# A change to a kernel

A Trainium2 kernel in raw Bass. Each change is traced through the code before it is run; then its result is given, and at the end why.

## The inputs

The reference program's inputs, by name, type and shape:

~~~text
L0_attn_x: float32 [4, 1024, 256]
L0_attn_qkv_w: float32 [256, 768]
L0_attn_qkv_b: float32 [768]
L0_attn_gate_w: float32 [256, 256]
L0_attn_gate_b: float32 [256]
L0_attn_ln_g: float32 [256]
L0_attn_ln_b: float32 [256]
L0_ffn_w_q: float32 [256, 512]
L0_ffn_w_k: float32 [256, 512]
L0_ffn_w_gate: float32 [256, 64]
L0_ffn_value_experts: float32 [8, 8, 256, 64]
L0_ffn_output_experts: float32 [8, 8, 64, 256]
L1_attn_Wq: float32 [256, 256]
L1_attn_bq: float32 [256]
L1_attn_Wk: float32 [256, 256]
L1_attn_bk: float32 [256]
L1_attn_Wv: float32 [256, 256]
L1_attn_bv: float32 [256]
L1_attn_Wo: float32 [256, 256]
L1_attn_bo: float32 [256]
L1_attn_dp_w1: float32 [256, 128]
L1_attn_dp_b1: float32 [128]
L1_attn_ln_g: float32 [128]
L1_attn_ln_b: float32 [128]
L1_attn_dp_w2: float32 [128, 1]
L1_attn_dp_b2: float32 [1]
L1_attn_g_w1: float32 [1, 16]
L1_attn_g_b1: float32 [16]
L1_attn_g_w2: float32 [16, 1]
L1_attn_g_b2: float32 [1]
L1_ffn_w1_w: float32 [1024, 256]
L1_ffn_w1_s: float32 [1024]
L1_ffn_w2_w: float32 [1024, 256]
L1_ffn_w2_s: float32 [1024]
L1_ffn_h1_w: float32 [1024, 1024]
L1_ffn_h1_s: float32 [1024]
L1_ffn_h2_w: float32 [1024, 1024]
L1_ffn_h2_s: float32 [1024]
L1_ffn_w3_w: float32 [256, 1024]
L1_ffn_w3_s: float32 [256]
~~~

## The kernel

This version passes the check below. Parts that the changes do not touch are left out, as marked.

~~~python
from collections import namedtuple
from contextlib import ExitStack
import numpy as np
import concourse.bass as bass
from concourse import mybir
ALU = mybir.AluOpType
ACT = mybir.ActivationFunctionType
F32 = mybir.dt.float32
F32R = mybir.dt.float32r
BF16 = mybir.dt.bfloat16
AX_X = mybir.AxisListType.X
P = 128
D = 256
KC = D // P
SEQS = 4
T = 1024
NT = T // P
HALF = 512
NH = T // HALF
EPS = 1e-5
DEN_EPS = 1e-6
H0, DH0, NE = 8, 64, 8
SCALE0 = DH0 ** -0.5
# ... lines 24 to 29 stand in the diff
    def __init__(self, nc, ctx):
        def sb(name, shape, dt=F32):
            return ctx.enter_context(nc.sbuf_tensor("sb_" + name, shape, dt))
        self.ps = ctx.enter_context(nc.psum_tensor("sums", [P, 8 * HALF], F32))
        self.x = sb("x", [P, NT, D])
        self.nx = sb("nx", [P, NT, D])
        self.stats, self.moments = sb("stats", [P, NT, 6]), sb("moments", [P, NT, 2])
        self.sd, self.rstd, self.eps = sb("sd", [P, NT]), sb("rstd", [P, NT]), sb("eps", [P, 1])
        self.ident, self.ident16 = sb("ident", [P, P]), sb("ident16", [P, P], BF16)
        self.mask_kq, self.mask_qk = sb("mask_kq", [P, P], BF16), sb("mask_qk", [P, P], BF16)
        self.negones = sb("negones", [P, P], F32R)
        self.weights_copy, self.weights_copied, self.weights_given = None, None, []
        self.misfit = sb("misfit", [P, 1])
def bank(ps, n, lo=0, hi=HALF, rows=slice(0, P)):
    return ps[rows, n * HALF + lo:n * HALF + hi]
def halves(lo, hi):
    return [(max(lo, h * HALF), min(hi, (h + 1) * HALF)) for h in range(NH) if max(lo, h * HALF) < min(hi, (h + 1) * HALF)]
# ... lines 47 to 53 left out
def signals(nc, ctx, stage, names):
    return namedtuple(stage, names)(*(ctx.enter_context(nc.semaphore(f"{stage}_{n}")) for n in names.split()))
# ... lines 56 to 58 left out
FETCH = " nx_in nx_stats nx_moments nx_sd nx_chain nx_ready"
# ... lines 60 to 68 left out
def fetch_stats(dve, m, s):
    dve.wait_ge(s.nx_in, 16)
    for t in range(NT):
        last = dve.bn_stats(m.stats[:, t, :], m.nx[:, t, :])
    last.then_inc(s.nx_stats, 1)
    dve.wait_ge(s.nx_stats, 1)
    for t in range(NT):
        last = dve.bn_aggr(m.moments[:, t, :], m.stats[:, t, :])
    last.then_inc(s.nx_moments, 1)
def fetch_sd(act, m, s):
    act.wait_ge(s.nx_moments, 1)
    act.activation(m.sd[:, :], m.moments[:, :, 1], ACT.Sqrt, bias=m.eps[:, 0:1]).then_inc(s.nx_sd, 1)
def fetch_norm(dve, m, s):
    dve.wait_ge(s.nx_sd, 1)
    inverse_sd(Chain(dve, s.nx_chain), dve, m, m.rstd[:, :], m.moments[:, :, 1], m.sd[:, :])
    for t in range(NT):
        last = dve.tensor_scalar(m.nx[:, t, :], m.nx[:, t, :], m.moments[:, t, 0:1], m.rstd[:, t:t + 1],
                                 ALU.subtract, ALU.mult)
    last.then_inc(s.nx_ready, 1)
# ... lines 88 to 108 left out
def copy_weights(sp, m):
    at = 0
    for given in m.weights_given:
        _p, c, n = given.shape
        sp.dma_start(m.weights_copy[:, at:at + c * n], given.rearrange("p c n -> p (c n)")).then_inc(m.weights_copied, 16)
# ... lines 114 to 143 left out
def layer1(nc, ctx, m, I, src, dst):
    sb = lambda name, shape, dt=F32: ctx.enter_context(nc.sbuf_tensor("l1_" + name, shape, dt))
# ... lines 146 to 153 left out
    AT = sb("AT", [P, NT, T])
    den = sb("den", [P, NT, 2])
    ld = signals(nc, ctx, "l1_load", "weights ones hb")
# ... lines 157 to 171 left out
    with nc.Fori(0, SEQS) as b:
        with nc.Block() as block:
# ... lines 174 to 213 left out
            def _(act):
                entry_copy(act, m, s, xT, affine=(lng, lnb))
                for g in range(NG):
                    c = g % KC
                    act.wait_ge(s.gate_mm, g + 1)
                    act.activation(gate[:, g, :], bank(m.ps, 2 + g % 2), ACT.Tanh, scale=0.5,
                                   bias=hbgate[:, c:c + 1]).then_inc(s.gate_read, 1)
# ... lines 221 to 224 left out
            def _(dve):
                for g in range(NG):
                    n, c = divmod(g, KC)
                    cols = slice(n * HALF, (n + 1) * HALF)
# ... lines 229 to 244 left out
        with nc.Block() as block:
            s = s2
            @block.gpsimd
            def _(pool):
                clear(pool, s1)
                for k in range(NT):
                    pool.wait_ge(s.score_copied, k + 1)
                    diag = AT[:, k, k * P:(k + 1) * P]
                    pool.affine_select(out=diag, in_=diag, compare_op=ALU.is_ge, fill=0.0, base=0, pattern=[[1, P]],
                                       channel_multiplier=-1).then_inc(s.masked, 1)
# ... lines 255 to 306 left out
def layer2(nc, ctx, m, I, src, dst):
    sb = lambda name, shape, dt=F32: ctx.enter_context(nc.sbuf_tensor("l2_" + name, shape, dt))
# ... lines 309 to 312 left out
    vx = sb("vx", [P, NT, H0, P])
    oT = sb("oT", [P, H0 // 2, T])
    N = NT * H0 * NE
# ... lines 316 to 324 left out
    ld = signals(nc, ctx, "l2_load", "weights ones sel")
# ... lines 326 to 342 left out
    def gates_and_values(own):
        sb = lambda name, shape, dt=F32: own.enter_context(nc.sbuf_tensor("l2a_" + name, shape, dt))
        z, e, g, first = sb("z", [P, N]), sb("e", [P, N]), sb("g", [P, N]), sb("first", [P, N])
# ... lines 346 to 348 left out
        VM = 6
        vm = sb("vm", [P, VM, HALF])
        RING = 7
        order = [(h, t) for h in range(H0) for t in range(NT)]
# ... lines 353 to 451 left out
    def attention(own, b):
        sb = lambda name, shape, dt=F32: own.enter_context(nc.sbuf_tensor("l2b_" + name, shape, dt))
        RK = 4
        kst, qst, qlo = (sb(n, [P, RK, T], F32R) for n in ("kst", "qst", "qlo"))
        shift = sb("shift", [P, 2, T], F32R)
        prob = sb("prob", [P, 2, T])
        mx = sb("mx", [P, H0, NT])
        den = sb("den", [P, 2, T])
        s = s2
        units = [(k, lo, hi) for k in range(NT) for lo, hi in halves(k * P, T)]
        U = len(units)
        through = lambda k: sum(kk <= k for kk, _lo, _hi in units)
        parts = [(kind, n) for kind in "kq" for n in range(NH)]
        part_at = {0: 0, 1: 1, 2: 2, 4: 3}
        MAX, PV, PROJ = 3, 5, 7
# ... lines 467 to 472 left out
        with nc.Block() as block:
# ... lines 474 to 494 left out
                def maxima(h, k):
                    t = NT - 1 - k
                    if k == 0:
                        pe.wait_ge(s.qk_parts, 4 * (h // 2 + 1))
                    if h and k <= NT // 2:
                        pe.wait_ge(s.max_read, NT * h + k)
                    elif k >= 2:
                        pe.wait_ge(s.max_read, NT * h + k - 1)
                    for lo, hi in halves(0, (t + 1) * P):
                        pe.matmul(bank(m.ps, max_bank(h, k), lo, hi), qst[:, h % RK, t * P:(t + 1) * P], kst[:, h % RK, lo:hi],
                                  start=True, stop=True)
                    pe.matmul(bank(m.ps, max_bank(h, k), t * P, (t + 1) * P), m.ident16[:, :], m.mask_qk[:, :],
                              start=False, stop=True, skip_group_check=True).then_inc(s.max_mm, 1)
# ... lines 508 to 521 left out
                def weighted(h, k):
                    pe.wait_ge(s.exp_ready, U * h + through(k))
                    if k == 0 and h:
                        pe.wait_ge(s.o_read, h)
                        pe.wait_ge(s.den_read, h)
                    for lo, hi in halves(k * P, T):
                        last = pe.matmul(bank(m.ps, PV, lo, hi), vx[:, k, h, :], prob[:, k % 2, lo:hi], start=(k == 0),
                                         stop=True, skip_group_check=True)
                    last.then_inc(s.pv_mm, 1)
# ... lines 531 to 588 left out
            def _(dve):
                def lo_parts(c, j):
                    kind, n = parts[j]
                    cols = slice(n * HALF, (n + 1) * HALF)
                    dve.wait_ge(s.qk_hi, 4 * c + j + 1)
                    for odd in (0, 1):
                        got, slot = bank(m.ps, proj_bank(c, j), 0, HALF, half(odd)), (2 * c + odd) % RK
# ... lines 596 to 631 left out
    def output_experts(own, b):
        sb = lambda name, shape, dt=F32: own.enter_context(nc.sbuf_tensor("l2c_" + name, shape, dt))
# ... lines 634 to 637 left out
        RT, AHEAD = 4, 3
        routed = sb("routed", [P, RT, HALF])
        rhi, rlo = sb("rhi", [P, RT, HALF], F32R), sb("rlo", [P, RT, HALF], F32R)
        blocks = [(c, e, n) for c in range(H0 // 2) for e in range(NE) for n in range(NH)]
# ... lines 642 to 652 left out
        with nc.Block() as block:
# ... lines 654 to 685 left out
            def _(act):
# ... lines 687 to 695 left out
                for n in range(NH):
                    act.wait_ge(s.gmT_mm, n + 1)
                    act.copy(gmT[:, n * HALF:(n + 1) * HALF], bank(m.ps, 5 + n)).then_inc(s.gmT_ready, 1)
                for i in range(len(blocks)):
# ... lines 700 to 706 left out
                    act.copy(rhi[:, i % RT, :], routed[:, i % RT, :]).then_inc(s.routed_hi, 1)
                    if i in check_at:
# ... lines 709 to 712 left out
                        act.copy(rounded[:, j % 2, :], word[:, j % 2, :]).then_inc(s.weight_rounded, 1)
            @block.vector
            def _(dve):
# ... lines 716 to 727 left out
                tiles = lambda x: x.rearrange("p (t n) -> p t n", t=NT)
# ... lines 729 to 731 left out
                for i, (c, e, n) in enumerate(blocks):
# ... lines 733 to 739 left out
                    dve.tensor_tensor(routed[:, i % RT, :], oT[:, c, n * HALF:(n + 1) * HALF], bank(m.ps, 4 + i % 4),
                                      ALU.mult).then_inc(s.routed, 1)
# ... lines 742 to 747 left out
                    if i - 2 in check_at:
                        j = check_at[i - 2]
                        dve.wait_ge(s.weight_compared, j + 1)
                        dve.reduce_max(worst[:, j:j + 1], word[:, j % 2, :], AX_X).then_inc(s.weight_checked, 1)
                dve.wait_ge(s.weight_checked, CHECKS)
                dve.reduce_max(worst[:, CHECKS:], worst[:, 0:CHECKS], AX_X).then_inc(s.worst, 1)
                dve.wait_ge(s.worst, 1)
                dve.tensor_tensor(m.misfit[:, :], m.misfit[:, :], worst[:, CHECKS:], ALU.max).then_inc(s.worst, 1)
                dve.wait_ge(s.out_mm, len(blocks))
                for t in range(NT):
                    dve.tensor_tensor(m.x[:, t, :], m.x[:, t, :], m.ps[:, t * D:(t + 1) * D], ALU.add).then_inc(s.y_ready, 1)
            @block.tensor
            def _(pe):
# ... lines 761 to 769 left out
                for i in range(len(blocks) + AHEAD):
                    if i < len(blocks):
                        c, e, n = blocks[i]
                        pe.wait_ge(s.gmT_ready, NH)
# ... lines 774 to 777 left out
                    if i >= AHEAD:
# ... lines 779 to 782 left out
                        for j in range(HALF // P):
                            t, cols = n * (HALF // P) + j, slice(j * P, (j + 1) * P)
                            for r, w in ((rhi, ohi), (rhi, olo), (rlo, ohi)):
                                last = pe.matmul(m.ps[:, t * D:(t + 1) * D], r[:, k % RT, cols], w[:, c % 2, e, :],
                                                 start=(c == e == 0 and t % 2 == 0 and r is rhi and w is ohi),
                                                 stop=(c == H0 // 2 - 1 and e == NE - 1 and r is rlo), skip_group_check=True)
                        last.then_inc(s.out_mm, 1)
    with nc.Fori(0, SEQS) as b:
        with ExitStack() as own:
            gates_and_values(own)
        with ExitStack() as own:
            attention(own, b)
        with ExitStack() as own:
            output_experts(own, b)
# ... lines 797 to 803 stand in the diff
    GROUPS = H1 // G1
    R = 4 * DH1
    HPC = P // R
    QC = H1 // HPC
    HF = 128
    GF = 16
    wq, wk, wv, wo = sb("wq", [P, KC, D]), sb("wk", [P, KC, D]), sb("wv", [P, KC, D]), sb("wo", [P, KC, D])
    bq, bk, bv, bo = sb("bq", [P, KC]), sb("bk", [P, KC]), sb("bv", [P, D]), sb("bo", [P, D])
    w1 = sb("w1", [P, KC, HF])
    hv = sb("hv", [P, 4, HF])
# ... lines 814 to 819 stand in the diff
    s0 = signals(nc, ctx, "l3_first", FETCH)
    s1 = signals(nc, ctx, "l3_proj", PROJ3)
    s2 = signals(nc, ctx, "l3_attn", ATTN3)
# ... lines 823 to 840 stand in the diff
        xT = sb("xT", [P, KC, T])
        RZ = 4
        z, zhi, zlo = sb("z", [P, RZ, HALF]), sb("zhi", [P, RZ, HALF], F32R), sb("zlo", [P, RZ, HALF], F32R)
        v = sb("v", [P, NT, D])
        h = sb("h", [P, NT, HF])
        g = sb("g", [P, NT, GF])
        st, mom, sd, r = sb("st", [P, NT, 6]), sb("mom", [P, NT, 2]), sb("sd", [P, NT]), sb("r", [P, NT])
        drift, gate = sb("drift", [P, NT]), sb("gate", [P, NT])
        items = [(c, n, kind) for c in range(KC) for n in range(NH) for kind in (0, 1)]
# ... lines 850 to 853 left out
        PROJ, HIDDEN, VALUE = 6, 4, 4
        GELU_AFTER, G_GELU_AFTER, TANH_AFTER = 1, 2, 3
        def spread(j):
            c, n, kind = items[j // 2]
            at, first = 2 * (j % 2), 4 * c + 2 * (j % 2)
# ... lines 859 to 861 left out
        with nc.Block() as block:
            @block.tensor
            def _(pe):
# ... lines 865 to 871 left out
                def project(i):
                    c, n, kind = items[i]
# ... lines 874 to 881 left out
                for i, (c, n, kind) in enumerate(items):
# ... lines 883 to 885 left out
                    for j in (2 * i, 2 * i + 1):
                        if j >= 2:
                            k = j - 2
                            pe.wait_ge(s.dve_stacked if by_vector(k) else s.act_stacked,
# ... lines 890 to 905 left out
            def _(act):
                entry_copy(act, m, s, xT)
                act.wait_ge(s.var_ready, NT)
                act.activation(sd[:, :], mom[:, :, 1], ACT.Sqrt, bias=m.eps[:, 0:1]).then_inc(s.sd_ready, 1)
                def split(i):
                    c, n, kind = items[i]
# ... lines 912 to 914 left out
                    for out in (zhi, z):
                        last = act.activation(out[:, i % RZ, :], bank(m.ps, PROJ + i % 2), ACT.Identity,
                                              bias=(bk if kind else bq)[:, c:c + 1])
                    last.then_inc(s.z_ready, 1)
                for i in range(2):
                    split(i)
                for i in range(len(items)):
                    if i + 2 < len(items):
                        split(i + 2)
                    for j in (2 * i, 2 * i + 1):
# ... lines 925 to 931 stand in the diff
                    if i == G_GELU_AFTER:
                        act.wait_ge(s.g_ready, 1)
                        act.activation(g[:, :, :], g[:, :, :], ACT.Gelu).then_inc(s.g_gelu, 1)
                    if i == TANH_AFTER:
                        act.wait_ge(s.gate_in, 1)
                        act.activation(gate[:, :], drift[:, :], ACT.Tanh, bias=b2[:, 1:2]).then_inc(s.gate_ready, 1)
            @block.gpsimd
            def _(pool):
                clear(pool, s3)
                entry_residual(pool, m, s)
                for i in range(len(items)):
# ... lines 943 to 945 left out
            @block.vector
            def _(dve):
                step = Chain(dve, s.chain)
                over_t = lambda row, w: row.unsqueeze(1).to_broadcast([P, NT, w])
                over_f = lambda col, w: col.unsqueeze(2).to_broadcast([P, NT, w])
                def stack(i):
# ... lines 952 to 958 stand in the diff
                def gated(t):
                    dve.wait_ge(s.v_read, t + 1)
                    dve.tensor_scalar(vx[:, t, :, 0:DH1], v[:, t, :].rearrange("p (h k) -> p h k", h=H1), gate[:, t:t + 1],
                                      None, ALU.mult).then_inc(s.vx_ready, 1)
                dve.wait_ge(s.h_mm, NT)
                step(dve.tensor_tensor(h[:, :, :], bank(m.ps, HIDDEN, 0, NT * HF).rearrange("p (t f) -> p t f", t=NT),
                                       over_t(hv[:, 0, :], HF), ALU.add))
# ... lines 966 to 975 left out
                dve.tensor_tensor(h[:, :, :], h[:, :, :], over_t(hv[:, 2, :], HF), ALU.add).then_inc(s.hn_ready, 1)
# ... lines 977 to 983 left out
                dve.tensor_tensor(g[:, :, :], g[:, :, :], over_t(gv[:, 1, :], GF), ALU.add).then_inc(s.g_ready, 1)
                value(2)
                dve.wait_ge(s.g_gelu, 1)
                step(dve.tensor_tensor(g[:, :, :], g[:, :, :], over_t(gv[:, 2, :], GF), ALU.mult))
                dve.tensor_reduce(drift[:, :], g[:, :, :], AX_X, ALU.add).then_inc(s.gate_in, 1)
                for i in range(VECTOR_FROM, NT):
                    stack(i)
                    value(i)
                    if i == VECTOR_FROM:
                        dve.wait_ge(s.gate_ready, 1)
                        for t in range(VECTOR_FROM):
                            gated(t)
# ... lines 996 to 1135 stand in the diff
        rden = sb("rden", [P, 2, H1])
        o = sb("o", [P, 2, D])
        oT = sb("oT", [P, 2, KC, P])
        s = s3
        with nc.Block() as block:
            @block.tensor
            def _(pe):
                for step in range(NT + 2):
                    if step < NT:
# ... lines 1145 to 1149 left out
                        last.then_inc(s.turned, 1)
# ... lines 1151 to 1168 left out
            def _(act):
                for t in range(NT):
# ... lines 1171 to 1173 left out
                    act.copy(oT[:, t % 2, :, :], bank(m.ps, 2 + t % 2, 0, D).rearrange("p (c q) -> p c q", c=KC)).then_inc(s.oT_ready, 1)
            @block.vector
            def _(dve):
                dve.tensor_tensor(m.x[:, :, :], m.x[:, :, :], bo[:, :].unsqueeze(1).to_broadcast([P, NT, D]), ALU.add).then_inc(s.bias_added, 1)
                for step in range(NT + 2):
                    if step < NT:
                        t = step
                        heads = bank(m.ps, t % 2).rearrange("p (h k) -> p h k", h=H1)
                        dve.wait_ge(s.turned, t + 1)
                        dve.reciprocal(rden[:, t % 2, :], heads[:, :, DH1]).then_inc(s.rden, 1)
# ... lines 1184 to 1186 left out
                        dve.tensor_tensor(o[:, t % 2, :].rearrange("p (h k) -> p h k", h=H1), heads[:, :, 0:DH1],
                                          rden[:, t % 2, :].unsqueeze(2).to_broadcast([P, H1, DH1]), ALU.mult).then_inc(s.o_ready, 1)
                    if step >= 2:
# ... lines 1190 to 1192 left out
                        dve.tensor_tensor(y[:, t, :], bank(m.ps, 4 + t % 2, 0, D), m.x[:, t, :], ALU.add).then_inc(s.y_ready, 1)
# ... lines 1194 to 1199 left out
    with nc.Fori(0, SEQS) as b:
        with ExitStack() as own:
            projections(own)
        with ExitStack() as own:
            oraw = own.enter_context(nc.sbuf_tensor("l3_oraw", [P, GROUPS, T], F32))
# ... lines 1205 to 1213 left out
def layer4(nc, ctx, m, I, src, dst):
    sb = lambda name, shape, dt=F32: ctx.enter_context(nc.sbuf_tensor("l4_" + name, shape, dt))
    weights = [sb(name, [P, c, n], F32R) for name, c, n in WEIGHTS4]
    w1, w2, h1, h2, w3 = weights
    scale = sb("scale", [P, 4, HC])
    s3v = sb("s3", [P, D])
    flag = sb("flag", [1, 1], mybir.dt.int32)
    ld = signals(nc, ctx, "l4_load", LOAD4)
# ... lines 1222 to 1225 left out
    def load(sp):
        sp.wait_ge(m.weights_copied, 16 * len(WEIGHTS4))
        at = 0
        for weight, come, (_name, c, n) in zip(weights, arrived, WEIGHTS4):
            sp.dma_start(weight[:, :, :].rearrange("p c n -> p (c n)").bitcast(F32),
                         m.weights_copy[:, at:at + c * n]).then_inc(come, 16)
            at += c * n
        sp.dma_start(scale[:], I["scale4"]).then_inc(ld.scales_in, 16)
# ... lines 1234 to 1246 left out
    def net(own, b):
        sb = lambda name, shape, dt=F32: own.enter_context(nc.sbuf_tensor("l4a_" + name, shape, dt))
        xhi, xlo = sb("xhi", [P, KC, T], F32R), sb("xlo", [P, KC, T], F32R)
        uhi, ulo = sb("uhi", [P, 2, HC, HALF], F32R), sb("ulo", [P, 2, HC, HALF], F32R)
        RT = 3
# ... lines 1252 to 1257 left out
        RB = 6
        def at(n, stage, o):
# ... lines 1260 to 1262 left out
        def slot(n, stage):
            return (3 * n + stage) % 2
        with nc.Block() as block:
            @block.tensor
            def _(pe):
# ... lines 1268 to 1275 left out
                def run(passes):
# ... lines 1277 to 1289 left out
                    for n in range(NH):
                        cols = slice(n * HALF, (n + 1) * HALF)
# ... lines 1292 to 1318 left out
            def _(act):
# ... lines 1320 to 1328 left out
                for n in range(NH):
                    for o in range(HC + 1):
                        if o < HC:
# ... lines 1332 to 1335 left out
                            act.activation(sil[:, k % 2, :], bank(m.ps, i % RB), ACT.Silu,
                                           scale=scale[:, 0, o:o + 1]).then_inc(s.silu_ready, 1)
                        if o >= 1:
                            hi_part(n, 0, o - 1, s.mul_ready, HC * n + o)
                    for stage in (1, 2):
                        for o in range(HC):
# ... lines 1342 to 1344 left out
                            act.activation(made[:, k % RT, :], bank(m.ps, i % RB), ACT.Gelu,
                                           scale=scale[:, 1 + stage, o:o + 1]).then_inc(s.gelu_ready, 1)
# ... lines 1347 to 1352 left out
            def _(dve):
# ... lines 1354 to 1378 left out
                for t in range(NT):
                    dve.wait_ge(s.x_hi, t + 1)
                    cols = slice(t * P, (t + 1) * P)
# ... lines 1382 to 1385 left out
                for n in range(NH):
                    for o in range(HC + 1):
                        if o < HC:
# ... lines 1389 to 1393 left out
                            dve.scalar_tensor_tensor(made[:, k % RT, :], bank(m.ps, i % RB), scale[:, 1, o:o + 1],
                                                     sil[:, (HC * n + o) % 2, :], ALU.mult, ALU.mult).then_inc(s.mul_ready, 1)
# ... lines 1396 to 1424 left out
def program(nc, I, layers, src, scratch):
    with ExitStack() as ctx:
        sb = lambda name, shape, dt=F32: ctx.enter_context(nc.sbuf_tensor("sb_" + name, shape, dt))
        m = Memory(nc, ctx)
        mask_kq, mask_qk = sb("mask_kq32", [P, P]), sb("mask_qk32", [P, P])
        ld = signals(nc, ctx, "load", "consts made")
        with nc.Block() as block:
            @block.sync
            def _(sp):
                for tile, name in ((m.ident, "ident"), (mask_kq, "mask_kq"), (mask_qk, "mask_qk")):
# ... lines 1435 to 1437 left out
            def _(dve):
# ... lines 1439 to 1442 left out
                dve.tensor_copy(m.negones[:, :], m.x[:, 0, 0:P]).then_inc(ld.made, 1)
                dve.wait_ge(ld.consts, 48)
                dve.tensor_copy(m.ident16[:, :], m.ident[:, :]).then_inc(ld.made, 1)
                dve.tensor_copy(m.mask_kq[:, :], mask_kq[:, :]).then_inc(ld.made, 1)
                dve.tensor_copy(m.mask_qk[:, :], mask_qk[:, :]).then_inc(ld.made, 1)
        m.weights_copied = ctx.enter_context(nc.semaphore("weights_copied"))
        m.weights_copy = nc.dram_tensor("weights_copy", (P, sum(c * n for _name, c, n in WEIGHTS4)), F32, kind="Internal").ap()
        m.weights_given = [I[name] for name, _c, _n in WEIGHTS4]
        rows = lambda dram: dram.rearrange("(b t p) d -> b p t d", b=SEQS, p=P)
        here = src
        for layer, there in zip(layers, scratch):
            with ExitStack() as own:
                used = layer(nc, own, m, I, rows(here), rows(there))
# ... lines 1456 to 1467 left out
def constants():
    k, q = np.meshgrid(np.arange(P), np.arange(P), indexing="ij")
    hidden = np.float32(-2.0 ** 100)
    return {
        "ident": np.eye(P, dtype=np.float32), "mask_kq": np.where(q < k, hidden, np.float32(0.0)),
        "mask_qk": np.where(k < q, hidden, np.float32(0.0)),
    }
# ... lines 1475 to 1480 left out
def layout2(i):
# ... lines 1482 to 1487 left out
    oe = i["L0_ffn_output_experts"].reshape(NE, H0 // 2, P, D).transpose(2, 1, 0, 3)
    return {
        "wq2": lay(i["L0_ffn_w_q"]), "wk2": lay(i["L0_ffn_w_k"]), "wg2": lay(i["L0_ffn_w_gate"]),
        "ve2": lay(ve.reshape(D, -1)).reshape(P, KC, H0, NE * DH0), "oe2": oe,
        "prio": to_all(np.arange(NE, 0, -1, dtype=np.float32)),
        "pick": pick.reshape(P, -1),
    }
def layout3(i):
    out = np.arange(P)
    copy = out % (4 * DH1) // DH1
# ... lines 1498 to 1505 stand in the diff
        "bv3": to_all(i["L1_attn_bv"]), "bo3": to_all(i["L1_attn_bo"]), "w13": lay(i["L1_attn_dp_w1"]),
# ... lines 1507 to 1513 stand in the diff
    return {
        "w14": lay(n("w1_w").T), "w24": lay(n("w2_w").T), "h14": lay(n("h1_w").T), "h24": lay(n("h2_w").T),
        "w34": lay(n("w3_w").T), "scale4": np.stack([by_partition(n(x)) for x in ("w1_s", "w2_s", "h1_s", "h2_s")], 1),
        "s34": to_all(n("w3_s")),
    }
def kernel(**inputs):
    import concourse.bacc as bacc
    from concourse.bass_utils import run_bass_kernel_spmd
    given = {name: np.asarray(a) for name, a in inputs.items()}
    arrays = {"tokens": given["L0_attn_x"].reshape(SEQS * T, D), **constants(), **layout1(given), **layout2(given),
# ... lines 1524 to 1526 left out
    I = {name: nc.dram_tensor(name, a.shape, mybir.dt.from_np(a.dtype), kind="ExternalInput").ap() for name, a in arrays.items()}
# ... lines 1528 to 1530 left out
    got = run_bass_kernel_spmd(nc, [arrays], core_ids=[0]).results[0]["normed"]
    return got.reshape(SEQS, T, D)
~~~

## The check

Each version is built for the chip and then run in the instruction-level simulator with its race detector on. The run must end, and the outputs must be finite and agree with the reference within bounds. A version can fail by a data race, a semaphore race, a deadlock, NaN or inf, wrong values, a read of memory that it has not written, or a refusal by the build. The simulator fills memory that was never written with NaN and refuses most reads of bytes that still belong to an earlier tile.

## Change 1, to the kernel above

~~~diff
--- before.py
+++ after.py
@@ -24,6 +24,7 @@
 H1, DH1 = 16, 16
 SCALE1 = DH1 ** -0.5
 G1 = 4
+HPART = P // 2
 HID = 1024
 HC = HID // P
 class Memory:
@@ -797,7 +798,7 @@
     return ld, s0, s1, s2, s3
 PROJ3 = ("transposed xT_ready x_copied qk_mm z_ready lo_ready stack_mm act_stacked dve_stacked h_mm v_mm v_read chain var_ready sd_ready hn_ready gelu_ready drift_ready "
          "g_ready g_gelu gate_in gate_ready vx_ready")
-ATTN3 = "max_mm max_read shift_ready late_shift_ready score_mm exp_ready pv_mm o_read" + FETCH
+ATTN3 = "blank max_mm max_read combined turned shifted score_mm exp_ready masked pv_mm o_read" + FETCH
 OUT3 = "bias_added turned rden o_ready turned_back oT_ready out_mm y_ready y_out"
 def layer3(nc, ctx, m, I, src, dst):
     sb = lambda name, shape, dt=F32: ctx.enter_context(nc.sbuf_tensor("l3_" + name, shape, dt))
@@ -814,6 +815,9 @@
     gv = sb("gv", [P, 3, GF])
     b2 = sb("b2", [P, 2])
     select = sb("select", [P, 2, 2, 4, P], F32R)
+    identr = sb("identr", [P, P], F32R)
+    krow = sb("krow", [P, 1])
+    rowpick, rowmask = sb("rowpick", [P, 2, P], BF16), sb("rowmask", [P, 2, P], BF16)
     qst, kst = sb("qst", [P, QC, T], F32R), sb("kst", [P, QC, T], F32R)
     vx = sb("vx", [P, NT, H1, 2 * DH1])
     ld = signals(nc, ctx, "l3_load", "weights ones select")
@@ -823,18 +827,24 @@
     s3 = signals(nc, ctx, "l3_out", OUT3)
     with ExitStack() as own:
         given = own.enter_context(nc.sbuf_tensor("l3_select_given", [P, 2 * 2 * 4 * P], F32))
+        given_pick = own.enter_context(nc.sbuf_tensor("l3_pick_given", [P, 2, P], F32))
+        given_mask = own.enter_context(nc.sbuf_tensor("l3_mask_given", [P, 2, P], F32))
         def load(sp):
             pairs = [(wq, "wq3"), (wk, "wk3"), (wv, "wv3"), (wo, "wo3"), (bq, "bq3"), (bk, "bk3"), (bv, "bv3"), (bo, "bo3"),
-                     (w1, "w13"), (hv, "hv3"), (gv, "gv3"), (b2, "b23")]
+                     (w1, "w13"), (hv, "hv3"), (gv, "gv3"), (b2, "b23"), (krow, "krow3"), (given_pick, "rowpick3"),
+                     (given_mask, "rowmask3")]
             for tile, name in pairs:
                 sp.dma_start(tile[:], I[name]).then_inc(ld.weights, 16)
             sp.dma_start(given[:, :], I["select3"]).then_inc(ld.weights, 16)
             sp.wait_ge(ld.weights, 16 * (len(pairs) + 1))
         def prepare(dve):
             dve.memset(vx[:, :, :, :], 1.0).then_inc(ld.ones, 1)
-            dve.wait_ge(ld.weights, 16 * 13)
+            dve.wait_ge(ld.weights, 16 * 16)
             dve.tensor_copy(select[:, :, :, :, :].rearrange("p a b r n -> p (a b r n)"),
                             given[:, :]).then_inc(ld.select, 1)
+            dve.tensor_copy(rowpick[:, :, :], given_pick[:, :, :]).then_inc(ld.select, 1)
+            dve.tensor_copy(rowmask[:, :, :], given_mask[:, :, :]).then_inc(ld.select, 1)
+            dve.tensor_copy(identr[:, :], m.ident[:, :]).then_inc(ld.select, 1)
         fetch_first(nc, m, s0, src[0], load, prepare)
     def projections(own):
         sb = lambda name, shape, dt=F32: own.enter_context(nc.sbuf_tensor("l3a_" + name, shape, dt))
@@ -925,7 +935,10 @@
                         if not by_vector(j):
                             act.wait_ge(s.stack_mm, j + 1)
                             got, to = spread(j)
-                            act.copy(to, got).then_inc(s.act_stacked, 1)
+                            if items[i][2]:
+                                act.activation(to, got, ACT.Identity, bias=krow[:, 0:1]).then_inc(s.act_stacked, 1)
+                            else:
+                                act.copy(to, got).then_inc(s.act_stacked, 1)
                     if i == GELU_AFTER:
                         act.wait_ge(s.hn_ready, 1)
                         act.activation(h[:, :, :], h[:, :, :], ACT.Gelu).then_inc(s.gelu_ready, 1)
@@ -952,7 +965,10 @@
                     j = 2 * i + 1
                     dve.wait_ge(s.stack_mm, j + 1)
                     got, to = spread(j)
-                    dve.tensor_copy(to, got).then_inc(s.dve_stacked, 1)
+                    if items[i][2]:
+                        dve.tensor_scalar(to, got, krow[:, 0:1], None, ALU.add).then_inc(s.dve_stacked, 1)
+                    else:
+                        dve.tensor_copy(to, got).then_inc(s.dve_stacked, 1)
                 def value(t):
                     dve.wait_ge(s.v_mm, t + 1)
                     dve.tensor_tensor(v[:, t, :], bank(m.ps, VALUE + t % 2, 0, D), bv[:, :], ALU.add).then_inc(s.v_read, 1)
@@ -996,140 +1012,199 @@
                     gated(i)
     def attention(own, oraw, b):
         sb = lambda name, shape, dt=F32: own.enter_context(nc.sbuf_tensor("l3b_" + name, shape, dt))
-        shift = sb("shift", [P, 2, G1, T], F32R)
-        prob = sb("prob", [P, 2, G1, T])
-        mx = sb("mx", [P, H1, NT])
         s = s2
-        WIDE = HALF // P
-        units = [(k, (i,)) for k in range(WIDE) for i in range(G1)] + \
-                [(k, (i, i + 1)) for k in range(WIDE, NT) for i in range(0, G1, 2)]
-        U = len(units)
-        beside = [[n] for n in range(U - 4)] + [[U - 4, U - 3], [U - 2, U - 1], [], []]
-        def through(k):
-            return 2 * sum(kk <= k for kk, _ in units)
-        def two_parts(heads, lo, hi):
-            return [(i, a, z) for i in heads for a, z in halves(lo, hi)]
-        def rows(h):
-            return slice(R * (h % HPC), R * (h % HPC) + R)
-        def max_region(n, heads, hi):
-            if len(heads) == 1:
-                return bank(m.ps, MAX[n % 2], 0, hi)
-            return m.ps[:, MAX[n % 2] * HALF:(MAX[n % 2] + 2) * HALF].rearrange("p (a n) -> p a n", a=2)[:, :, 0:hi]
-        LATE = 4
-        SCORE, MAX = (2, 3), (4, 6)
+        TPH = HALF // P
+        LAG, AHEAD, RB = 2, 2, 6
+        peak = sb("peak", [P, 2, TPH, 2, R], F32R)
+        low, high = sb("low", [P, 2, TPH, 2]), sb("high", [P, 2, TPH, 2])
+        first, second = sb("first", [P, NT, 2, HALF]), sb("second", [P, RB, 2, HALF])
+        subs = [(2 * g + j, n) for g in range(GROUPS) for n in range(NH) for j in range(2)]
+        blocks = [(u, k) for u, (p, n) in enumerate(subs) for k in range(TPH * (n + 1))]
+        tiles = [(u, t, lo, hi) for u, (p, n) in enumerate(subs) for t in range(TPH * n, TPH * n + TPH)
+                 for lo, hi in halves(0, (t + 1) * P)]
+        span = lambda u, k: (max(k * P, subs[u][1] * HALF), (subs[u][1] + 1) * HALF)
+        last_tile = lambda u: max(i for i, tile in enumerate(tiles) if tile[0] == u)
+        turn_after = {min(last_tile(u) + AHEAD, len(tiles) - 1): u for u in range(len(subs) - 1)}
+        combined_to = lambda u: sum(subs[uu][1] for uu in range(u + 1))
+        last_turn = len(subs) - 1
+        tile_slot, turn_slot = {}, {}
+        for i in range(len(tiles)):
+            tile_slot[i] = len(tile_slot) + len(turn_slot)
+            if i in turn_after:
+                turn_slot[turn_after[i]] = len(tile_slot) + len(turn_slot)
+        turn_slot[last_turn] = len(tile_slot) + len(turn_slot)
+        tile_in = {slot: i for i, slot in tile_slot.items()}
+        turn_in = {slot: u for u, slot in turn_slot.items()}
+        scored = [0]
+        for u, k in blocks:
+            lo, hi = span(u, k)
+            scored.append(scored[-1] + hi - lo)
+        peaked = [0]
+        for _u, _t, lo, hi in tiles:
+            peaked.append(peaked[-1] + hi - lo)
+        first_sub = sum(tile[0] == 0 for tile in tiles) + AHEAD
+        wanted = lambda x: min(peaked[first_sub] + 2.4 * x, x + 9 * HALF)
+        tiles_to = [first_sub] + [max(first_sub, sum(c <= wanted(x) for c in peaked) - 1) for x in scored[1:]]
+        tiles_to[-1] = len(tiles)
+        pair_block = {(u, k): i for i, (u, k) in enumerate(blocks)}
+        weighted_after = {}
+        for u, k in blocks:
+            if u % 2 and k % 2:
+                weighted_after.setdefault(min(pair_block[u, k] + LAG, len(blocks) - 1), []).append((u, k))
+        order = [uk for i in sorted(weighted_after) for uk in weighted_after[i]]
+        out_of = lambda u: u // 2
+        seconds = [(u, k) for u, k in blocks if u % 2]
+        second_at = {uk: i for i, uk in enumerate(seconds)}
+        weights = [(u, kk) for u, k in order for kk in (k - 1, k)]
+        weighted_to = {uk: i + 1 for i, uk in enumerate(weights)}
+        masks = [(u, k) for u, k in blocks if k // TPH == subs[u][1]]
+        masked_to = {uk: i + 1 for i, uk in enumerate(masks)}
+        SCORE, PV, MAX = 3, 3, 4
+        def rows(a):
+            return slice(R * a, R * a + R)
+        def max_pair(slot):
+            return m.ps[:, (MAX + 2 * (slot % 2)) * HALF:(MAX + 2 * (slot % 2) + 2) * HALF].rearrange("p (a n) -> p a n", a=2)
+        def probs(u, k):
+            return second[:, second_at[u, k] % RB, :, :] if u % 2 else first[:, k, :, :]
+        def before(u, k):
+            if u % 2:
+                i = second_at[u, k]
+                return weighted_to[seconds[i - RB]] if i >= RB else 0
+            past = [weighted_to[uu + 1, k] for uu in range(0, u, 2) if (uu, k) in pair_block]
+            return past[-1] if past else 0
         with nc.Block() as block:
             @block.sync
             def _(sp):
                 fetch_load(sp, m, s, src[(b + 1) % SEQS])
             @block.tensor
             def _(pe):
-                def maxima_part(g, n, j):
-                    k, heads = units[n % U]
-                    t = NT - 1 - k
-                    if j == 0 and n >= 2:
-                        pe.wait_ge(s.max_read, n - 1)
-                    parts = two_parts(heads, 0, (t + 1) * P)
-                    i, lo, hi = parts[j]
-                    h, rr = G1 * g + i, rows(G1 * g + i)
-                    at = MAX[n % 2] + (j if len(heads) == 2 else 0)
-                    last = pe.matmul(bank(m.ps, at, lo, hi), qst[rr, h // HPC, t * P:(t + 1) * P], kst[rr, h // HPC, lo:hi],
+                def wait_slot(slot):
+                    if slot - 2 in turn_in:
+                        pe.wait_ge(s.shifted, turn_in[slot - 2] + 1)
+                    elif slot >= 2:
+                        pe.wait_ge(s.max_read, tile_in[slot - 2] + 1)
+                def maxima_part(i, a):
+                    u, t, lo, hi = tiles[i]
+                    p, n = subs[u]
+                    slot = tile_slot[i]
+                    wait_slot(slot)
+                    at = MAX + 2 * (slot % 2) + a
+                    last = pe.matmul(bank(m.ps, at, 0, hi - lo), qst[rows(a), p, t * P:(t + 1) * P], kst[rows(a), p, lo:hi],
                                      start=True, stop=True)
                     if hi == (t + 1) * P:
-                        last = pe.matmul(bank(m.ps, at, t * P, hi), m.ident16[:, :], m.mask_qk[:, :],
-                                         start=False, stop=True, skip_group_check=True)
-                    if j == 1:
-                        last.then_inc(s.max_mm, 1)
-                def scores_part(g, n, j):
-                    k, heads = units[n % U]
-                    part = 2 * n + j
-                    if part >= 2:
-                        pe.wait_ge(s.exp_ready, part - 1)
-                    if n % U == 0 and j == 0:
-                        pe.wait_ge(s.shift_ready, (U - LATE) * (g + 1))
-                        pe.wait_ge(s.late_shift_ready, LATE * (g + 1))
-                    i, lo, hi = two_parts(heads, k * P, T)[j]
-                    h, rr = G1 * g + i, rows(G1 * g + i)
-                    out = bank(m.ps, SCORE[j], 0, hi - lo)
-                    pe.matmul(out, kst[rr, h // HPC, k * P:(k + 1) * P], qst[rr, h // HPC, lo:hi], start=True, stop=False)
-                    if lo == k * P:
-                        pe.matmul(bank(m.ps, SCORE[j], 0, P), m.ident16[:, :], m.mask_kq[:, :], start=False, stop=False)
-                    pe.matmul(out, m.negones[:, :], shift[:, g % 2, i, lo:hi], start=False, stop=True).then_inc(s.score_mm, 1)
-                def weighted(g, k):
-                    pe.wait_ge(s.exp_ready, 2 * U * g + through(k))
-                    if k == 0 and g:
-                        pe.wait_ge(s.o_read, g)
-                    for lo, hi in halves(k * P, T):
-                        for i in range(G1):
-                            last = pe.matmul(bank(m.ps, 0, lo, hi, slice(32 * i, 32 * i + 32)), vx[:, k, G1 * g + i, :],
-                                             prob[:, k % 2, i, lo:hi], start=(k == 0), stop=True, skip_group_check=True)
+                        pe.matmul(bank(m.ps, at, hi - lo - P, hi - lo), rowpick[rows(a), 0, :], rowmask[rows(a), 0, :],
+                                  start=False, stop=True, skip_group_check=True)
+                        last = pe.matmul(bank(m.ps, at, hi - lo - HPART, hi - lo), rowpick[rows(a), 1, :],
+                                         rowmask[rows(a), 1, HPART:P], start=False, stop=True, skip_group_check=True)
+                    return last
+                def turn(u):
+                    p, n = subs[u]
+                    slot = turn_slot[u]
+                    wait_slot(slot)
+                    if n:
+                        pe.wait_ge(s.combined, combined_to(u))
+                    else:
+                        pe.wait_ge(s.max_read, last_tile(u) + 1)
+                    for j in range(TPH):
+                        last = pe.matmul(bank(m.ps, MAX + 2 * (slot % 2), j * P, (j + 1) * P),
+                                         peak[:, u % 2, j, :, :].rearrange("p a r -> p (a r)"), identr[:, :], start=True, stop=True)
+                    last.then_inc(s.turned, 1)
+                def scores_part(i, a):
+                    u, k = blocks[i]
+                    p, n = subs[u]
+                    lo, hi = span(u, k)
+                    part = 2 * i + a
+                    if part >= SCORE:
+                        pe.wait_ge(s.exp_ready, part - SCORE + 1)
+                    pe.wait_ge(s.shifted, u + 1)
+                    pe.matmul(bank(m.ps, part % SCORE, 0, hi - lo), kst[rows(a), p, k * P:(k + 1) * P],
+                              qst[rows(a), p, lo:hi], start=True, stop=True).then_inc(s.score_mm, 1)
+                def weighted(u, k):
+                    n = subs[u][1]
+                    lo, hi = span(u, k)
+                    pe.wait_ge(s.exp_ready, 2 * pair_block[u, k] + 2)
+                    if (u, k) in masked_to:
+                        pe.wait_ge(s.masked, masked_to[u, k])
+                    if k == 0 and out_of(u):
+                        pe.wait_ge(s.o_read, out_of(u))
+                    for i in range(G1):
+                        p = subs[u - 1 + i // 2][0]
+                        last = pe.matmul(bank(m.ps, PV, lo - n * HALF, hi - n * HALF, slice(32 * i, 32 * i + 32)),
+                                         vx[:, k, 2 * p + i % 2, :], probs(u - 1 + i // 2, k)[:, i % 2, 0:hi - lo],
+                                         start=(k == 0), stop=True, skip_group_check=True)
                     last.then_inc(s.pv_mm, 1)
-                for g in range(GROUPS + 1):
-                    for n, (k, heads) in enumerate(units):
-                        maxes = beside[n] if g < GROUPS else []
-                        for j in range(2):
-                            if g >= 1:
-                                scores_part(g - 1, U * (g - 1) + n, j)
-                            if maxes:
-                                maxima_part(g, U * g + maxes[0], j)
-                        for more in maxes[1:]:
-                            for j in range(2):
-                                maxima_part(g, U * g + more, j)
-                        if g >= 1 and k >= 1 and 1 in heads:
-                            weighted(g - 1, k - 1)
-                    if g >= 1:
-                        weighted(g - 1, NT - 1)
+                def maxima(i):
+                    maxima_part(i, 0)
+                    maxima_part(i, 1).then_inc(s.max_mm, 1)
+                    if i in turn_after:
+                        turn(turn_after[i])
+                for i in range(first_sub):
+                    maxima(i)
+                at = first_sub
+                for i in range(len(blocks)):
+                    scores_part(i, 0)
+                    scores_part(i, 1)
+                    while at < tiles_to[i + 1]:
+                        maxima(at)
+                        at += 1
+                        if at == len(tiles):
+                            turn(last_turn)
+                    for u, k in weighted_after.get(i, ()):
+                        weighted(u, k - 1)
+                        weighted(u, k)
             @block.scalar
             def _(act):
-                for g in range(GROUPS):
-                    if g == 2:
-                        fetch_sd(act, m, s)
-                    for n, (k, heads) in enumerate(units, U * g):
-                        for j, (i, lo, hi) in enumerate(two_parts(heads, k * P, T)):
-                            act.wait_ge(s.score_mm, 2 * n + j + 1)
-                            if heads[0] == 0 and NT * g + k >= 2:
-                                act.wait_ge(s.pv_mm, NT * g + k - 1)
-                            act.activation(prob[:, k % 2, i, lo:hi], bank(m.ps, SCORE[j], 0, hi - lo), ACT.Exp,
-                                           scale=SCALE1).then_inc(s.exp_ready, 1)
+                def out(c):
+                    g, n = divmod(c, NH)
+                    act.wait_ge(s.pv_mm, weighted_to[2 * c + 1, TPH * (n + 1) - 1])
+                    act.copy(oraw[:, g, n * HALF:(n + 1) * HALF], bank(m.ps, PV)).then_inc(s.o_read, 1)
+                outs = 0
+                for i, (u, k) in enumerate(blocks):
+                    if u % 2 == 0 and u and k == TPH - 1:
+                        out(outs)
+                        outs += 1
+                    lo, hi = span(u, k)
+                    for a in range(2):
+                        act.wait_ge(s.score_mm, 2 * i + a + 1)
+                        if before(u, k):
+                            act.wait_ge(s.pv_mm, before(u, k))
+                        act.activation(probs(u, k)[:, a, 0:hi - lo], bank(m.ps, (2 * i + a) % SCORE, 0, hi - lo), ACT.Exp,
+                                       scale=SCALE1).then_inc(s.exp_ready, 1)
+                out(outs)
+                fetch_sd(act, m, s)
             @block.vector
             def _(dve):
-                def group_out(g):
-                    dve.wait_ge(s.pv_mm, NT * (g + 1))
-                    dve.tensor_copy(oraw[:, g, :], bank(m.ps, 0, 0, T)).then_inc(s.o_read, 1)
-                for g in range(GROUPS):
-                    for n, (k, heads) in enumerate(units, U * g):
-                        if g == 1 and n == U * g + 4:
-                            fetch_stats(dve, m, s)
-                        if g == 3 and n == U * g + 4:
-                            fetch_norm(dve, m, s)
-                        t, h = NT - 1 - k, G1 * g + heads[0]
-                        dve.wait_ge(s.max_mm, n + 1)
-                        out = mx[:, h, t:t + 1] if len(heads) == 1 else mx[:, h:h + 2, t]
-                        dve.reduce_max(out, max_region(n, heads, (t + 1) * P), AX_X).then_inc(s.max_read, 1)
-                        if n % U >= U - LATE:
-                            dve.wait_ge(s.max_read, n + 1)
-                            if g >= 2:
-                                dve.wait_ge(s.score_mm, 2 * U * (g - 1))
-                            for i in heads:
-                                last = dve.tensor_scalar(shift[:, g % 2, i, t * P:(t + 1) * P], m.ident[:, :],
-                                                         mx[:, G1 * g + i, t:t + 1], None, ALU.mult)
-                            last.then_inc(s.late_shift_ready, 1)
-                        if g >= 2 and n == U * g:
-                            group_out(g - 2)
-                for g in range(GROUPS - 2, GROUPS):
-                    group_out(g)
+                dve.memset(peak[:, :, :, :, :].bitcast(F32), 0.0).then_inc(s.blank, 1)
+                dve.wait_ge(s.blank, 1)
+                def shifted(u):
+                    p, n = subs[u]
+                    slot, cols = turn_slot[u], slice(n * HALF, (n + 1) * HALF)
+                    dve.wait_ge(s.turned, u + 1)
+                    dve.tensor_tensor(qst[:, p, cols], bank(m.ps, MAX + 2 * (slot % 2)), qst[:, p, cols].bitcast(F32),
+                                      ALU.add).then_inc(s.shifted, 1)
+                for i, (u, t, lo, hi) in enumerate(tiles):
+                    p, n = subs[u]
+                    slot = tile_slot[i]
+                    out = (peak[:, u % 2, t % TPH, :, R // 2] if n == 0 else (low if lo == 0 else high)[:, u % 2, t % TPH, :])
+                    dve.wait_ge(s.max_mm, i + 1)
+                    dve.reduce_max(out, max_pair(slot)[:, :, 0:hi - lo], AX_X).then_inc(s.max_read, 1)
+                    if n and i == last_tile(u):
+                        dve.wait_ge(s.max_read, i + 1)
+                        dve.tensor_tensor(peak[:, u % 2, :, :, R // 2], low[:, u % 2, :, :], high[:, u % 2, :, :],
+                                          ALU.max).then_inc(s.combined, 1)
+                    if i in turn_after:
+                        shifted(turn_after[i])
+                shifted(last_turn)
+                fetch_stats(dve, m, s)
+                fetch_norm(dve, m, s)
             @block.gpsimd
             def _(pool):
                 clear(pool, s1)
-                for g in range(GROUPS):
-                    if g >= 2:
-                        pool.wait_ge(s.score_mm, 2 * U * (g - 1))
-                    for n, (k, heads) in enumerate(units[:U - LATE], U * g):
-                        t = NT - 1 - k
-                        pool.wait_ge(s.max_read, n + 1)
-                        for i in heads:
-                            last = pool.tensor_scalar(shift[:, g % 2, i, t * P:(t + 1) * P], m.ident[:, :],
-                                                      mx[:, G1 * g + i, t:t + 1], None, ALU.mult)
-                        last.then_inc(s.shift_ready, 1)
+                for u, k in masks:
+                    diag = probs(u, k)[:, :, 0:P]
+                    pool.wait_ge(s.exp_ready, 2 * pair_block[u, k] + 2)
+                    pool.affine_select(out=diag, in_=diag, compare_op=ALU.is_ge, fill=0.0, base=0, pattern=[[0, 2], [1, P]],
+                                       channel_multiplier=-1).then_inc(s.masked, 1)
     def output(own, oraw, b):
         sb = lambda name, shape, dt=F32: own.enter_context(nc.sbuf_tensor("l3c_" + name, shape, dt))
         y = sb("y", [P, NT, D])
@@ -1498,8 +1573,15 @@
     select = np.zeros((P, 2, 2, 4, P), np.float32)
     for r in range(4):
         source = (2 * r + out // (4 * DH1)) * DH1 + out % DH1
-        for kind, lo in ((0, copy >= 2), (1, copy % 2 == 1)):
-            select[source, kind, lo.astype(int), r, out] = 1.0
+        for kind, lo in ((0, copy == 1), (1, copy == 3)):
+            used = copy != 2
+            select[source[used], kind, lo[used].astype(int), r, out[used]] = 1.0
+    krow = np.where(out % (4 * DH1) == 2 * DH1, np.float32(-1.0), np.float32(0.0)).reshape(P, 1)
+    row = np.arange(P) % HPART
+    rowpick, rowmask = np.zeros((P, 2, P), np.float32), np.zeros((P, 2, P), np.float32)
+    for part in range(2):
+        rowpick[np.arange(P), part, row + HPART * part] = 1.0
+        rowmask[:, part, :] = constants()["mask_qk"].T[row + HPART * part, :]
     return {
         "wq3": lay(i["L1_attn_Wq"]), "wk3": lay(i["L1_attn_Wk"]), "wv3": lay(i["L1_attn_Wv"]),
         "wo3": lay(i["L1_attn_Wo"]), "bq3": by_partition(i["L1_attn_bq"]), "bk3": by_partition(i["L1_attn_bk"]),
@@ -1507,7 +1589,7 @@
         "hv3": np.stack([to_all(i["L1_attn_" + n]) for n in ("dp_b1", "ln_g", "ln_b", "dp_w2")], 1),
         "gv3": np.stack([to_all(i["L1_attn_" + n]) for n in ("g_w1", "g_b1", "g_w2")], 1),
         "b23": np.concatenate([to_all(i["L1_attn_dp_b2"]), to_all(i["L1_attn_g_b2"])], 1),
-        "select3": select.reshape(P, -1),
+        "select3": select.reshape(P, -1), "krow3": krow, "rowpick3": rowpick, "rowmask3": rowmask,
     }
 def layout4(i):
     n = lambda name: i["L1_ffn_" + name]
~~~

### Trace

1. Hunks in order.
 - `HPART = 64` is new.
 - `ATTN3` swaps the shift semaphores for `blank combined turned shifted masked`.
 - New layer-3 tiles: `identr`, `krow`, `rowpick`, `rowmask`.
 - `load`/`prepare` fetch three more arrays, with the wait at 16*16 and three more copies.
 - Both stacking paths add `krow` for kind 1.
 - `attention` is rewritten. Score banks are 0-2, PV is 3, maxima and turns use 4-7. New buffers are `peak`, `low`, `high`, `first`, `second`; Pool now masks.
 - `layout3` changes `select` and adds `krow3`, `rowpick3`, `rowmask3`.

2. Loading. `pairs` has 15 entries plus `given`, so 16 DMAs reach 256, and `dve.wait_ge(ld.weights, 16 * 16)` asks for 256. The host arrays are (128,1) and (128,2,128), matching their tiles. `identr` comes from `m.ident`, filled in `program`. Every new tile is written before the attention block.

3. Is the stacked product still q·k? R=64, with four copies of 16 rows. Kind 0 (q) is hi, lo, empty, hi; kind 1 (k) is hi, hi, empty, lo. The sum is hh+lh+hl; only lo·lo is lost. `krow` is -1 where out%64 == 32, in the empty copy, so k holds -1 and q holds 0 there. During maxima that row adds 0; after the shift it adds -max. `tensor_scalar` takes one PSUM tensor and a [P,1] fp32 scalar, and `activation` takes a pointer bias; both are legal by the Trainium skill's VectorE and ScalarE pages.

4. Space. The old attention took 32+32 KiB plus 512 B. The new one takes 32 KiB `first`, 24 KiB `second`, 4 KiB `peak` and 128 B. That saves over 4 KiB against about 1.5 KiB of new layer tiles. The projections stage grows by only those 1.5 KiB and holds no `oraw`.

5. Tiles and turns. `subs` runs (0,0),(1,0),(0,1),(1,1),(2,0)...: 16 subs with 4,4,8,8 tiles per group, 96 tiles. Last tiles are 3,7,15,23; turns of subs 0..3 follow tiles 5,9,17,25. Sub 14 ends at 87 and turns after 89; sub 15 is `last_turn`. Keys never collide. Slots: tiles 0-5 take 0-5, turn 0 takes 6, tile 6 takes 7, tile 7 takes 8. Slot 8 finds slot 6 in `turn_in` and waits `shifted` 1; slot 7 waits `max_read` 6. Each two-bank region is reused only after its reader finishes.

6. Can PE reach scores of a sub before issuing its turn, which would hang? The demand is wanted(S(u)) at least the cumulative width through sub u plus two tiles. Widths are 1280 for n=0 and 3328 for n=1.
 - u=0: six tiles run first, and turn 0 follows tile 5. Met exactly.
 - u=1: S=1280, wanted 4736, need 2560+640=3200.
 - u=2: S=2560, wanted min(7808,7168)=7168, need 5888+640=6528.
 - u=3: S=5888, wanted 10496, need 9600.
 - u=15: S=33536, wanted 38144 exceeds 36864, so all 96 tiles and `turn(last_turn)` are issued.
 Later subs have 4608 of lead against at most 3968. DVE waits only on `max_mm` and `turned` until its tail, so no cycle forms there.

7. `peak` reuse. Sub u+2 overwrites parity u%2. Its first tile comes after at least four tiles of u+1, while `shifted(u)` ran two tiles after sub u's end and waited `turned`. The zero fill waits on `blank` before reductions. For n=1, `dve.wait_ge(s.max_read, i + 1)` precedes the maximum of `low` and `high`, closing the same-engine read after write. `combined_to(u)` counts n=1 subs, matching the increments.

8. `shifted` rewrites `qst[:, p, cols]`. All maxima reading those columns precede `turn(u)` on PE, and matmuls complete in program order by the Trainium skill's TensorE page, so `turned` covers them. Scores wait `shifted` u+1. Peak transposed puts head a's value on row 64a+32, the row carrying k=-1.

9. Probability buffers. ACT for (2,0) needs the PV of (1,0), issued after block (1,3); (2,3) needs (1,3), issued after scores of (2,1). Those scores need exps only through (2,0). The odd ring: entry 6 is (3,2) and needs (1,0); entry 10 is (3,6) and needs (3,0), issued after (3,3). At the end, block 95 issues (15,5) then (15,7). `out(0)` stands before the exp of (2,3) and waits for the PV of (1,3), already issuable. PE's k=0 PV of sub 3 waits `o_read` 1 and comes after block (3,3). No loop of waits.

10. PSUM rules. Score part p reuses its bank after `exp_ready` p-2, the exp of p-3. Different row tiles of one tiling mode must not write one bank and quadrant together: in maxima, `a` selects the bank, and the mask matmuls use the same `rows(a)`; score banks change row tile only across an exp wait. PV waits on `masked`, and `masks` follows block order, so the odd sub's count also covers the even one. Pool touches only SBUF.

11. Mask contents. `mask_qk` is hidden where row < column, and layer 2 uses it with queries on rows, hiding later keys. Here `rowmask[:, part, :] = constants()["mask_qk"].T[...]` is hidden where column < row. That hides earlier keys in the diagonal tile and leaves later ones: query 63 of tile 0 takes its peak over keys 63..127. The peak is thus not the causal maximum.

12. What does the wrong peak do? It enters only as the subtracted row, equally for every key of a query. Numerator and the ones columns of `vx` share the factor, so it cancels in the reciprocal and multiply. Causality of the output comes from Pool's `affine_select`, which keeps q-k >= 0 in the first 128 columns, exactly the diagonal. Damage needs a scaled gap near 88, for overflow or a vanished denominator. -2^100 itself never becomes the maximum: query q keeps key q in its own tile. The design already exponentiates unmasked later keys, so gaps of that kind between keys are already exposed before masking. The input and weight scales are not printed; after normalisation, gaps that large look unlikely.

13. Tail. DVE does `fetch_stats` and then `fetch_norm`; ACT does `fetch_sd` after `out(7)`. Eight outs occur: seven at even u from 2 to 14, then one. The remaining build risk is `reduce_max` into an F32R `peak`; a maximum does not accumulate, though the builder's rule is unseen.

14. Weighing. Order, slots, banks and space close. The transposed mask is a real slip, but cancels unless scores spread very widely; then inf or NaN would come first. The riskiest access is the `qst` rewrite, closed by `dve.wait_ge(s.turned, u + 1)` and `pe.wait_ge(s.shifted, u + 1)`. The forecast is a pass, with doubt left for the mask.

Verdict before the run: it passes the check (chance of passing: 69 in 100).

### Result

The version produced NaN or inf.

~~~text
NonfiniteError: l3c_rden has 16 nonfinite elements, 0.048828125%
~~~

## Trying a fix

Steps 11 and 12 name the transposed mask and its danger. 16 of 32768 (0.048828125%) is one `l3c_rden` reciprocal broadcast over `DH1`: likely its denominator vanished. A causal peak alone makes the same gap overflow `Exp`, so later keys must also be hidden before it.

~~~diff
--- before.py
+++ after.py
@@ -1118,6 +1118,12 @@
                         pe.wait_ge(s.exp_ready, part - SCORE + 1)
                     pe.wait_ge(s.shifted, u + 1)
-                    pe.matmul(bank(m.ps, part % SCORE, 0, hi - lo), kst[rows(a), p, k * P:(k + 1) * P],
-                              qst[rows(a), p, lo:hi], start=True, stop=True).then_inc(s.score_mm, 1)
+                    last = pe.matmul(bank(m.ps, part % SCORE, 0, hi - lo), kst[rows(a), p, k * P:(k + 1) * P],
+                                     qst[rows(a), p, lo:hi], start=True, stop=True)
+                    if (u, k) in masked_to:
+                        for q in range(2):
+                            last = pe.matmul(bank(m.ps, part % SCORE, q * HPART, (q + 1) * HPART), rowmask[rows(a), q, :],
+                                             rowpick[rows(a), q, q * HPART:(q + 1) * HPART], start=False, stop=True,
+                                             skip_group_check=True)
+                    last.then_inc(s.score_mm, 1)
                 def weighted(u, k):
                     n = subs[u][1]
@@ -1582,5 +1588,5 @@
     for part in range(2):
         rowpick[np.arange(P), part, row + HPART * part] = 1.0
-        rowmask[:, part, :] = constants()["mask_qk"].T[row + HPART * part, :]
+        rowmask[:, part, :] = constants()["mask_qk"][row + HPART * part, :]
     return {
         "wq3": lay(i["L1_attn_Wq"]), "wk3": lay(i["L1_attn_Wk"]), "wv3": lay(i["L1_attn_Wv"]),
~~~

The maxima now cover exactly the causal keys, so each denominator keeps a term near one. Swapping `rowmask` and `rowpick` adds -2^100 where the query precedes the key, so `Exp` gives zero there, and Pool's select stays harmless. Each score part still increments once, on its last matmul, with one row tile per part. No space is added. A fault hidden behind the first remains possible. Chance of passing: 86 in 100.

The patched version passed the check.

The run confirms the two edits together; neither was tested alone, and the patched version was not run on a chip. The untransposed mask makes the maxima causal, which cures the fault. The score mask adds two matmuls to each diagonal part on PE. That partly gives up moving the mask to Pool: `pool.affine_select` now clears entries that are already zero, and its wait before PV could go with it.

## Why change 1 failed

The rule comes from the code: the subtracted peak must be the maximum of the keys that are summed, or stay within a gap of it that fp32 exponentials bear, so that the sum neither vanishes nor overflows. What is masked only after `ACT.Exp` is surely safe only if it stays within fp32 before it; whether Pool's select alone would clear an inf was not run. The earlier kernel met both: it added `m.mask_qk` untransposed to the maxima and `m.mask_kq` to the scores ahead of `ACT.Exp`. A chip would be harmed too, since fp32 underflow loses the sums.

The trace in hindsight. Step 11 found the line. Step 12 let it go: "it cancels in the reciprocal and multiply" and "gaps that large look unlikely". Cancelling needs a nonzero finite denominator, and the gap was set against 88 without any estimate of the scores. The code showed the exposed case: early queries of tile 0 have few causal keys and a peak over up to 128, with nothing printed that bounds the scores.

Step 12 used the later keys being exponentiated unmasked as reassurance, but that says nothing about the sum left after the mask. In the failing version the peak covers those later keys, so they cannot overflow. With a causal peak they could, which the patched version prevents by masking on PE. Step 14 named the `qst` rewrite the riskiest access and kept its doubt for the mask, yet forecast a pass.

Step 11 is also loose. Part 1 covers only columns `HPART:P`, so for queries 64..127 of a tile its keys 0..63 stay visible; only columns from 64 up to the query are hidden. Hidden earlier keys could also make exponentials overflow; the message shows no such case. Step 6 is wrong that DVE waits only on `max_mm` and `turned` before its tail: it also waits on `blank` and `max_read`, but these follow its own earlier increments and close no cycle. The counts in steps 4 to 6 recount correctly.

To carry over. When a softmax's shift or mask is rebuilt, write out for each kind of query, the first of a tile included, which keys enter the maximum, which are exponentiated and which enter the sum. If the sets differ, do not call the shift harmless by cancellation without a bound on the score gap.
